# A change to a kernel

A Trainium2 kernel in raw Bass. Each change is traced through the code before it is run; then its result is given, and at the end why.

## The inputs

The reference program's inputs, by name, type and shape:

~~~text
dense_ctx: float32 [2048, 16]
ids: int32 [2048, 39]
tbl_0: float32 [1000, 16]
tbl_1: float32 [125000, 16]
tbl_2: float32 [1250, 16]
tbl_3: float32 [12500, 16]
tbl_4: float32 [125000, 16]
tbl_5: float32 [1000, 16]
tbl_6: float32 [1000, 16]
tbl_7: float32 [125000, 16]
tbl_8: float32 [1250, 16]
tbl_9: float32 [1250, 16]
tbl_10: float32 [125000, 16]
tbl_11: float32 [125000, 16]
tbl_12: float32 [1000, 16]
tbl_13: float32 [12500, 16]
tbl_14: float32 [1250, 16]
tbl_15: float32 [12500, 16]
tbl_16: float32 [1000, 16]
tbl_17: float32 [1000, 16]
tbl_18: float32 [125000, 16]
tbl_19: float32 [1000, 16]
tbl_20: float32 [125000, 16]
tbl_21: float32 [1250, 16]
tbl_22: float32 [12500, 16]
tbl_23: float32 [1250, 16]
tbl_24: float32 [125000, 16]
tbl_25: float32 [1000, 16]
tbl_26: float32 [12500, 16]
tbl_27: float32 [12500, 16]
tbl_28: float32 [1000, 16]
tbl_29: float32 [12500, 16]
tbl_30: float32 [12500, 16]
tbl_31: float32 [1000, 16]
tbl_32: float32 [125000, 16]
tbl_33: float32 [125000, 16]
tbl_34: float32 [1000, 16]
tbl_35: float32 [12500, 16]
tbl_36: float32 [12500, 16]
tbl_37: float32 [12500, 16]
tbl_38: float32 [1000, 16]
W_top1: float32 [272, 512]
b_top1: float32 [512]
W_top2: float32 [512, 256]
b_top2: float32 [256]
W_top3: float32 [256, 1]
L0_rec_w0: float32 [39, 39, 128]
L0_rec_w1: float32 [39, 64, 128]
L0_rec_w2: float32 [39, 64, 128]
L0_rec_b0: float32 [128]
L0_rec_b1: float32 [128]
L0_rec_b2: float32 [128]
~~~

## The kernel

This version passes the check below. Parts that the changes do not touch are left out, as marked.

~~~python
import numpy as np
import concourse.bass as bass
from concourse import mybir
from concourse.alu_op_type import AluOpType as ALU
from contextlib import ExitStack
BATCH, FIELDS, DIM = 2048, 39, 16
MAPS = 128
HALF = MAPS // 2
ROWS = 128
GROUPS = BATCH // ROWS
CHAN = DIM // 2
COLS = ROWS * CHAN
BANK = 512
CHUNKS = 2 * GROUPS
SHIFTS = FIELDS // 2 + 1
PER0 = 3
N0 = -(-SHIFTS // PER0)
N1 = -(-FIELDS // 2)
TILES = N1 + N0 + N1
TRIPLE = FIELDS * PER0
PERIODS = 2
FLAT = FIELDS * DIM
TURNED = -(-FLAT // 128)
PIECE = 2
PIECES = N1 // PIECE
RING0 = 4
D1, D2, D3, DENSE = 272, 512, 256, 16
CTX = 64 + DENSE
PAIRED = range(0, N1)
SQUARED = range(N1, N1 + N0)
LAST = range(N1 + N0, TILES)
PLAN = "FVFPPPFPFFDPFDVFFPFV" "FFFFFFF" "FPFFFVPFDPVFDPPDFPFV"
SPLIT, ON_DVE = "VDP", "VD"
NP, NH = 8, 4
LATE = 2
RELU0_AT, RELU1_AT, RELU2_AT = N1 + N0 - 1 + 3, N1 - 1 + 2, 3
SUB, SUB_D = 3, 2
KEEP_AT = 30
SUM01_AT, SUM2_AT = 27, 14
TURN_AT, COPY_AT, WRITE_AT, GATHER_AT = 13, 15, 16, 20
TURN0_AT, COPY0_AT, WRITE0_AT, GATHER0_AT = 26, 27, 28, 27
GATHERED_AHEAD = 20
EARLY_BLOCKS = 3
FIRST_AT = 46
BLOCKS = [range(FIELDS)[128 // DIM * q:128 // DIM * (q + 1)] for q in range(TURNED)]
OFFSET, AFTER = 3, 12
TOP_TILES, FEATS_TILES, FH_TILES = 4, 8, 12
CTX_AT = (6, 8, 12, 14, 16)
CAST_AT, W1L_AT, FEATS_AT = (36, 39), 38, 45
def layer_of(j):
    return 1 if j in PAIRED else 0 if j in SQUARED else 2
def rows_of(j):
    if j in SQUARED:
        u = j - N1
        return FIELDS * min(PER0, SHIFTS - PER0 * u)
    t = j if j in PAIRED else j - N1 - N0
    return HALF * min(2, FIELDS - 2 * t)
def stacked(j):
    return PLAN[j] == "V" and rows_of(j) == HALF
def rank(j, kinds):
    return sum(PLAN[i] in kinds for i in range(j))
def slot(j, kinds, ring):
    short = -rank(TILES, kinds) % ring
    whole = rank(TILES, kinds) - short * (ring - 1)
    assert whole >= 0
    r = rank(j, kinds)
    return r % ring if r < whole else (r - whole) % (ring - 1)
WEIGHT_ORDER = [*PAIRED, *LAST, *SQUARED]
PLAIN = [j for j in WEIGHT_ORDER if PLAN[j] == "F"]
PARTED = [j for j in WEIGHT_ORDER if PLAN[j] in SPLIT]
SQUARED_ORDER = [j for j in SQUARED if PLAN[j] == "F"] + [j for j in SQUARED if PLAN[j] in SPLIT]
PLAIN0 = sum(PLAN[j] == "F" for j in SQUARED)
PARTED0 = N0 - PLAIN0
def weight_slot(j):
    return (PLAIN if PLAN[j] == "F" else PARTED).index(j)
def pairs():
    firsts, taken = [], set()
    for j in [*PAIRED[:-2], *LAST[:-2]]:
        if j not in taken and "D" not in PLAN[j:j + 2] and slot(j + 1, PLAN, NP) == slot(j, PLAN, NP) + 1:
            firsts.append(j)
            taken |= {j, j + 1}
    return firsts
def earlier(j, kinds, ring):
    for back, upto in ((0, j), (1, TILES)):
        for i in reversed(range(upto)):
            if PLAN[i] in kinds and slot(i, kinds, ring) == slot(j, kinds, ring):
                return back, i
def gather_slots(behind):
    free = [p for p in range(behind + 1, 2 * TILES) if PLAN[p % TILES] != "P"]
    among = [p for p in free if p % TILES in SQUARED]
    rest = [p for p in free if p % TILES not in SQUARED]
    need = FIELDS - len(among)
    return sorted(among + [rest[i * len(rest) // need] for i in range(need)])
GATHERS, GATHERS0 = gather_slots(GATHER_AT), gather_slots(GATHER0_AT)
DOUBLED = pairs()
FIRST_D = [next((j for j in of if PLAN[j] == "D"), None) for of in (PAIRED, LAST)]
assert all(PLAN[j] != "D" or j + SUB_D <= of[-1] for of in (PAIRED, LAST) for j in of)
class Turn:
    def __init__(self, loop, plus):
        self.loop, self.plus = loop, plus
        self.fixed, self.odd = loop is None, plus % 2
    def shift(self, n):
        return Turn(self.loop, self.plus + n)
    def number(self):
        return self.plus
    def real(self):
        return not self.fixed or 0 <= self.plus < CHUNKS
    def count(self, per, plus):
        return self.linear(2 * per, per * self.plus + plus)
    def group(self, per, plus):
        return self.linear(per, per * (self.plus // 2) + plus)
    def linear(self, per, plus):
        return plus if self.fixed else self.loop * per + plus
def turns(engine, emit, loops=GROUPS - 1):
    for j in range(TILES):
        emit(Turn(None, -1), j)
    for p in range(2 * TILES + OFFSET):
        emit(Turn(None, p // TILES), p % TILES)
    with engine.Fori(1, loops) as g:
        for p in range(OFFSET, OFFSET + 2 * TILES):
            emit(Turn(g, p // TILES), p % TILES)
    for p in range(2 * loops * TILES + OFFSET, CHUNKS * TILES + AFTER):
        emit(Turn(None, p // TILES), p % TILES)
def build(nc, a, out):
    f32, f32r, i32 = mybir.dt.float32, mybir.dt.float32r, mybir.dt.int32
    ACT, AX = mybir.ActivationFunctionType, mybir.AxisListType
    ALL = "FVDP"
    plan_f = PLAN.count("F")
    plan_r = TILES - plan_f
    x_periods = nc.dram_tensor("x_periods", (GROUPS, PERIODS, FLAT, ROWS), f32, kind="Internal").ap()
    kept = nc.dram_tensor("features", (GROUPS, 128, 2 * ROWS), f32, kind="Internal").ap()
    ctx = ExitStack()
    with ctx:
        def sb(name, shape, dt=f32):
            return ctx.enter_context(nc.sbuf_tensor(name, shape, dt))
        def ps(name, banks):
            return ctx.enter_context(nc.psum_tensor(name, [128, banks * BANK], f32))
        def sem(name):
            return ctx.enter_context(nc.semaphore(name))
        with nc.sbuf_tensor("spread_r", [128, N1, COLS], f32r) as spread_r:
# ... lines 141 to 151 left out
        landed = sb("landed", [ROWS, FIELDS, DIM])
        x = sb("x", [128, TURNED, ROWS])
        with nc.sbuf_tensor("shifted_r", [TRIPLE, RING0, COLS], f32r) as shifted_r, \
                nc.sbuf_tensor("x_thrice_r", [TRIPLE, COLS], f32r) as x_thrice_r:
            pass
        shifted = sb("shifted", [TRIPLE, RING0, COLS])
        x_thrice = sb("x_thrice", [TRIPLE, COLS])
        direct01 = sb("direct01", [128, COLS])
# ... lines 160 to 162 left out
        with nc.sbuf_tensor("low", [128, NP, COLS], f32r) as low:
# ... lines 164 to 167 left out
        maps1, maps2 = ps("maps1", 2), ps("maps2", 2)
        sides = [maps1, maps2]
        s_const = sem("s_const")
        s_parts = sem("s_parts")
        s_plain = sem("s_plain")
        s_w0 = sem("s_w0")
        s_cast = sem("s_cast")
        s_prep = sem("s_prep")
        s_first = sem("s_first")
        s_first_g = [sem(f"s_first_g{q}") for q in range(TURNED)]
        s_first_t = sem("s_first_t")
        s_first_x = sem("s_first_x")
        s_first_w = sem("s_first_w")
        s_all = sem("s_all")
        s_ids = sem("s_ids")
        s_mark = sem("s_mark")
        s_gather = sem("s_gather")
        s_turned = sem("s_turned")
        s_x = sem("s_x")
        s_written = sem("s_written")
        s_thrice = sem("s_thrice")
        s_shifted = [sem(f"s_shifted{u}") for u in range(N0)]
        s_spread = [sem(f"s_spread{q}") for q in range(PIECES)]
        s_prod = sem("s_prod")
        s_square = sem("s_square")
# ... lines 193 to 220 left out
        def n_kind(turn, j, kinds):
            at_start = sum(PLAN[i] in kinds for i in SQUARED)
            if turn.fixed and turn.number() < 0:
                return rank(j, kinds) - rank(N1, kinds)
            if turn.fixed and turn.number() == CHUNKS - 1 and j in LAST:
                return turn.count(rank(TILES, kinds), rank(j, kinds))
            return turn.count(rank(TILES, kinds), at_start + rank(j, kinds))
        def low_done(turn, j):
            if PLAN[j] == "P":
                return s_lowp, n_kind(turn, j, "P") + 1
            return s_lowv, n_kind(turn, j, ON_DVE) + 1
        def made(turn, j):
            if PLAN[j] == "D":
                return zacc[(turn.odd + 1) % 2]
            return prod[:, slot(j, ALL, NP), :]
        def n_tile(turn, j, plus=0):
            if turn.fixed and turn.number() < 0:
                return j - N1 + plus
            missing = N0 - LATE if turn.fixed and turn.number() == CHUNKS - 1 and j in LAST else 0
            return turn.count(TILES, N0 + LATE + j - missing + plus)
        def n_late(turn, j):
            return n_tile(turn, j, LATE)
        def tail(of):
            split = [j for j in of if PLAN[j] in SPLIT]
            return split[-1] if split and split[-1] + LATE >= of[-1] else None
        def n_whole(turn, of):
            end = tail(of)
            extra = 1 + (0 if end is None else end + LATE - of[-1])
            return n_tile(turn, of[-1], extra)
        def step_back(turn, j, n):
            for _ in range(n):
                j -= 1
                if j < 0:
                    turn, j = turn.shift(-1), TILES - 1
                    if turn.fixed and turn.number() < 0:
                        return None
                if not has(turn, j):
                    return None
            return turn, j
        def n_prod(turn, j):
            return turn.count(2 * N1, j if j in PAIRED else j - N0)
        def n_square(turn, j):
            return turn.shift(1).count(N0, j - N1)
        def has(turn, j):
            if j in SQUARED:
                return turn.shift(1).real()
            return turn.real()
        def before(turn, j, kinds, ring):
            back, i = earlier(j, kinds, ring)
            then = turn.shift(-back) if back else turn
            if then.fixed and not has(then, i):
                return before(then, i, kinds, ring) if then.number() >= 0 or i in LAST else None
            return then, i
        staged = spread[:, :, :].rearrange("p t c -> p (t c)")
# ... lines 275 to 279 left out
        def mlp(parts, n):
            at[0] += n
            assert at[0] <= N1 * COLS
            return staged[0:parts, at[0] - n:at[0]], staged_r[0:parts, at[0] - n:at[0]]
        def cut(views, shape):
            return [v.rearrange("p (t n) -> p t n", t=shape) for v in views]
# ... lines 286 to 299 left out
        assert top_end <= TOP_TILES * COLS and feats_end <= FEATS_TILES * COLS and fh_end <= FH_TILES * COLS
        m_h1, m_h1l = [v[:, 0:4, :].rearrange("p s (h c) -> p (s h) c", c=BANK) for v in (prod, low)]
        m_h2 = prod[:, 4:6, :].rearrange("p s (h c) -> p (s h) c", c=BANK)
        m_y = prod[0:1, 6:8, :].rearrange("p s c -> p (s c)")
        def mlp_bank(k):
            return zacc[k % 4 // 2][:, k % 2 * BANK:(k % 2 + 1) * BANK]
        PER = BANK // ROWS
        block = ctx.enter_context(nc.Block())
        def turned_in(n):
            return maps1 if n.fixed and n.number() == 2 else maps2
        def first_bank(q):
            return q % 2 * BANK
        def square_rows(u, late):
            if late:
                return [(FIRST_FIELDS - PER0 * u, FIELDS - PER0 * u)]
            return [run for run in ((0, FIRST_FIELDS - PER0 * u), (FIELDS - PER0 * u, FIELDS)) if run[0] < run[1]]
        def thrice_rows(s, late):
            if late:
                return [run for run in ((0, s), (FIRST_FIELDS + s, FIELDS)) if run[0] < run[1]]
            return [(s, FIRST_FIELDS + s)]
        FIRST_FIELDS = len(BLOCKS[0]) * (TURNED - 1)
        EXTRA_THRICE = 16 * sum(len(thrice_rows(s, late)) for s in range(PER0) for late in (0, 1)) - 16 * PER0
        EXTRA_SHIFTED = [16 * PER0 * (len(square_rows(u, 0)) + len(square_rows(u, 1)) - 1) if u < RING0 else 0
                         for u in range(N0)]
        def chunk0(first, rows):
            flat = x_periods[0, :, :, :].rearrange("k (f d) b -> (k f) (d b)", d=DIM)
            return flat[first:first + rows, 0:COLS]
        def load_thrice0(engine, late):
            for s in range(PER0):
                for lo, hi in thrice_rows(s, late):
                    engine.dma_start(x_thrice[s * FIELDS + lo:s * FIELDS + hi, :], chunk0(FIELDS - s + lo, hi - lo)
                                     ).then_inc(s_thrice, 16)
        def load_shifted0(engine, u, late):
            for s in range(PER0):
                for lo, hi in square_rows(u, late):
                    engine.dma_start(shifted[s * FIELDS + lo:s * FIELDS + hi, u, :], chunk0(PER0 * u + lo, hi - lo)
                                     ).then_inc(s_shifted[u], 16)
        @block.sync
        def _(sp):
            ids = a["ids"]
            sp.dma_start(rows_id[:, :], ids[0:ROWS, :]).then_inc(s_first, 16)
            sp.dma_start(all_ids[:, :, :], ids.rearrange("(g p) f -> p g f", p=ROWS)).then_inc(s_all, 16)
            sp.dma_start(ident[:, :], a["ident"]).then_inc(s_const, 16)
            sp.dma_start(parts_in[:, 0:plan_r - PARTED0, :], a["w_parted"]).then_inc(s_parts, 16)
            sp.dma_start(w_plain[0:TRIPLE, plan_f - PLAIN0:plan_f, :], a["w0_ab"][:, 0:PLAIN0, :]).then_inc(s_w0, 16)
            sp.dma_start(w0_other, a["w0_ba"]).then_inc(s_w0, 16)
            if PARTED0:
                sp.dma_start(parts_in[0:TRIPLE, plan_r - PARTED0:plan_r, :], a["w0_ab"][:, PLAIN0:N0, :]).then_inc(s_w0, 16)
            sp.dma_start(w_plain[:, 0:plan_f - PLAIN0, :], a["w_plain"]).then_inc(s_plain, 16)
            sp.dma_start(bias[:, :], a["bias"]).then_inc(s_const, 16)
            sp.dma_start(small[:, :], a["small"]).then_inc(s_const, 16)
            whole = (TURNED - 1) * 128
            def group_of(n):
                return n.group(1, 0)
            def write_x(n):
                sp.wait_ge(s_x, n.group(1, 1))
                for k in range(PERIODS):
                    to = x_periods[bass.ds(group_of(n), 1), k, :, :]
                    sp.dma_start(to[:, 0:whole, :].rearrange("g (q p) b -> (g p) q b", p=128), x[:, 0:TURNED - 1, :]
                                 ).then_inc(s_written, 16)
                    sp.dma_start(to[:, whole:FLAT, :].rearrange("g p b -> (g p) b"), x[0:FLAT - whole, TURNED - 1, :]
                                 ).then_inc(s_written, 16)
            def period(n, first, rows):
                flat = x_periods[bass.ds(group_of(n), 1), :, :, :].rearrange("g k (f d) b -> (g k f) (d b)", d=DIM)
                return flat[first:first + rows, n.odd * COLS:(n.odd + 1) * COLS]
            def load_shifted(n, u):
                for s in range(rows_of(N1 + u) // FIELDS):
                    sp.dma_start(shifted[s * FIELDS:(s + 1) * FIELDS, u % RING0, :], period(n, PER0 * u, FIELDS)
                                 ).then_inc(s_shifted[u], 16)
            def load_first(n):
                if n.fixed and n.number() < 2:
                    sp.wait_ge(s_first_w, 16 * PERIODS * TURNED)
                else:
                    sp.wait_ge(s_written, n.group(32 * PERIODS, 0))
                for s in range(PER0):
                    sp.dma_start(x_thrice[s * FIELDS:(s + 1) * FIELDS, :], period(n, FIELDS - s, FIELDS)
                                 ).then_inc(s_thrice, 16)
                for u in range(RING0):
                    load_shifted(n, u)
            def load_spread(n, q):
                for h in range(2):
                    first = h * FIELDS + 2 * PIECE * q + h
                    tiles = len(range(2 * PIECE * q + h, min(FIELDS, 2 * PIECE * (q + 1)), 2))
                    src = period(n, first, 2 * tiles - 1)[0:2 * tiles - 1:2, :]
                    sp.dma_start(spread[h * HALF:(h + 1) * HALF, PIECE * q:PIECE * q + tiles, :],
                                 src.unsqueeze(0).to_broadcast([HALF, tiles, COLS])).then_inc(s_spread[q], 16)
            def write_block(q):
                rows = min(128, FLAT - 128 * q)
                if q < TURNED - 1:
                    sp.wait_ge(s_first_x, q + 1)
                else:
                    sp.wait_ge(s_x, 1)
                for k in range(PERIODS):
                    sp.dma_start(x_periods[0, k, 128 * q:128 * q + rows, :], x[0:rows, q, :]).then_inc(s_first_w, 16)
            for q in range(TURNED):
                write_block(q)
                sp.wait_ge(s_first_w, 16 * PERIODS * (q + 1))
                if q < EARLY_BLOCKS:
                    for piece in (2 * q, 2 * q + 1):
                        load_spread(Turn(None, 0), piece)
                elif q < TURNED - 1:
                    load_thrice0(sp, 0)
                    for u in range(RING0):
                        load_shifted0(sp, u, 0)
                else:
                    load_thrice0(sp, 1)
                    load_shifted0(sp, 0, 1)
            def load_context():
                sp.wait_ge(s_square, CHUNKS * N0)
                sp.dma_start(m_dense, a["dense_t"]).then_inc(s_dense, 16)
                sp.dma_start(m_w1d, a["w_top1d"]).then_inc(s_dense, 16)
            def load_top():
                sp.dma_start(m_w1, a["w_top1"]).then_inc(s_mlp, 16)
                sp.dma_start(m_w2, a["w_top2"]).then_inc(s_mlp, 16)
            def load_features(n):
                sp.wait_ge(s_kept, 16 * PER * (n + 1))
                sp.dma_start(m_feats[:, PER * n:PER * (n + 1), :, :].rearrange("p g w b -> p g (w b)"),
                             kept[PER * n:PER * (n + 1), :, :].rearrange("g p c -> p g c")).then_inc(s_feats[n], 16)
            def emit(turn, j):
                nxt, after = turn.shift(1), turn.shift(2)
                if j == (WRITE0_AT if turn.fixed and turn.number() == 0 else WRITE_AT) and not turn.odd and after.real():
                    write_x(after)
                u = j - N1 - 1 + RING0
                if RING0 <= u < N0 and nxt.real():
                    sp.wait_ge(s_square, nxt.count(N0, u - RING0 + 1))
                    load_shifted(nxt, u)
                if turn.fixed and turn.number() == -1 and j == SQUARED[-1]:
                    for q in range(2 * EARLY_BLOCKS, PIECES):
                        load_spread(nxt, q)
                if turn.fixed and turn.number() == CHUNKS - 1:
                    if j == 0:
                        load_context()
                    if j == LAST[TOP_TILES - 1] + 1:
                        sp.wait_ge(s_prod, n_prod(turn, LAST[TOP_TILES - 1]) + 1)
                        load_top()
                    if j == LAST[FEATS_TILES - 1] + 1:
                        sp.wait_ge(s_prod, n_prod(turn, LAST[FEATS_TILES - 1]) + 1)
                        for n in range(3):
                            load_features(n)
                q = (j - LAST[0]) // PIECE
                if j in LAST and (j - LAST[0]) % PIECE == PIECE - 1 and turn.real() and nxt.real():
                    sp.wait_ge(s_prod, n_prod(turn, j) + 1)
                    load_spread(nxt, q)
                if j == FIRST_AT and after.real():
# ... lines 444 to 453 left out
        def _(pool):
            tables = [a[f"tbl_{f}"] for f in range(FIELDS)]
            nc.gpsimd.memset(mark[:, :], 0.0).then_inc(s_mark, 1)
            def gather(first, last, of=None, rows=rows_id):
                for f in range(first, last):
                    nc.gpsimd.indirect_dma_start(
                        out=landed[:, f, :], out_offset=None, in_=tables[f],
                        in_offset=bass.IndirectOffsetOnAxis(ap=rows[:, f:f + 1], axis=0),
                    ).then_inc(of or s_gather, 16)
            def touch():
                nc.gpsimd.tensor_tensor(mark[:, 0:1], mark[:, 0:1], mark[:, 1:2], ALU.add).then_inc(s_mark, 1)
            def numbers(n, group):
                pool.wait_ge(s_turned, n.group(1, 0))
                pool.wait_ge(s_mark, n.group(2, -3))
                touch()
                nc.gpsimd.tensor_copy(rows_id[:, :], all_ids[:, bass.ds(group, 1), :].rearrange("p g f -> p (g f)")
                                      ).then_inc(s_ids, 1)
                pool.wait_ge(s_ids, n.group(1, -1))
                pool.wait_ge(s_mark, n.group(2, -2))
                touch()
            def low_part(turn, j):
                rows, at_ = rows_of(j), slot(j, ALL, NP)
                pool.wait_ge(s_round, n_kind(turn, j, SPLIT) + 1)
                nc.gpsimd.tensor_tensor(low[0:rows, at_, :], prod[0:rows, at_, :], high[0:rows, slot(j, SPLIT, NH), :],
                                        ALU.subtract).then_inc(s_lowp, 1)
            def gather_second(f):
                if f in BLOCKS[-1]:
                    pool.wait_ge(s_turned, 1)
                elif f % len(BLOCKS[0]) == 0:
                    pool.wait_ge(s_first_t, f // len(BLOCKS[0]) + 1)
                gather(f, f + 1, rows=all_ids[:, 1, :])
            def emit(turn, j):
                if turn.fixed and turn.number() == -1 and j == 0:
                    pool.wait_ge(s_first, 16)
                    for q, fields in enumerate(BLOCKS):
                        gather(fields[0], fields[-1] + 1, s_first_g[q])
                    pool.wait_ge(s_all, 16)
                    for f in range(GATHERED_AHEAD):
                        gather_second(f)
                if PLAN[j] == "P" and has(turn, j):
                    low_part(turn, j)
                if turn.fixed and turn.number() == 0 and GATHERED_AHEAD + j < FIELDS:
                    gather_second(GATHERED_AHEAD + j)
                if turn.fixed and turn.number() == CHUNKS - 1 and j == 0:
                    pool.wait_ge(s_square, CHUNKS * N0)
                    nc.gpsimd.memset(m_wc.bitcast(f32), 0.0)
                    nc.gpsimd.memset(m_ctx.bitcast(f32), 0.0).then_inc(s_gaps, 1)
                if turn.fixed and turn.number() == CHUNKS - 1 and j == W1L_AT:
                    pool.wait_ge(s_cast_top, 1)
                    nc.gpsimd.tensor_tensor(m_w1l, m_w1, m_w1h, ALU.subtract).then_inc(s_top, 1)
                fetched = turn.shift(3 if turn.odd else 4)
                if fetched.real() and (not turn.fixed or turn.number() >= 0):
                    begins = turn.fixed and turn.number() < 2
                    if j == (GATHER0_AT if begins else GATHER_AT) and not turn.odd:
                        numbers(fetched, fetched.group(1, 0))
                    places = GATHERS0 if begins else GATHERS
                    if turn.odd * TILES + j in places:
                        f = places.index(turn.odd * TILES + j)
                        gather(f, f + 1)
            turns(pool, emit, GROUPS - 2)
# ... lines 514 to 516 left out
        def _(act):
            def copy_block(q):
                rows = min(128, FLAT - 128 * q)
                if q < TURNED - 1:
                    act.wait_ge(s_first_t, q + 1)
                else:
                    act.wait_ge(s_turned, 1)
                nc.scalar.activation(x[0:rows, q, :], maps2[0:rows, first_bank(q):first_bank(q) + ROWS], ACT.Copy
                                     ).then_inc(s_first_x if q < TURNED - 1 else s_x, 1)
            act.wait_ge(s_parts, 16)
            parts12 = plan_r - PARTED0
            nc.scalar.activation(w_high[:, 0:parts12, :], parts_in[:, 0:parts12, :], ACT.Copy).then_inc(s_cast, 1)
            for q in range(TURNED):
                copy_block(q)
            if PARTED0:
                act.wait_ge(s_prep, 1)
                nc.scalar.activation(w_high[0:TRIPLE, parts12:plan_r, :], parts_in[0:TRIPLE, parts12:plan_r, :], ACT.Copy
                                     ).then_inc(s_cast, 1)
            act.wait_ge(s_first_w, 16 * PERIODS * TURNED)
            for u in range(1, RING0):
                load_shifted0(act, u, 1)
            def take(turn, layer):
                z = zacc[(turn.odd + {1: 0, 0: 1, 2: 0}[layer]) % 2]
                b = bias[:, layer:layer + 1]
                if layer == 2:
                    act.wait_ge(s_mm, n_whole(turn, LAST))
                    if not turn.fixed or turn.number() > 0:
                        act.wait_ge(s_sum2, turn.count(1, 0))
                    nc.scalar.activation(direct2[:, :], z[:, :], ACT.Relu, bias=b).then_inc(s_z2, 1)
                    return
                if layer == 0:
                    act.wait_ge(s_mm, n_whole(turn, SQUARED))
                    if turn.real():
                        act.wait_ge(s_prod, turn.count(2 * N1, N1))
                        act.wait_ge(s_sum01, turn.count(1, 1))
                    if turn.fixed and turn.number() == 0:
                        act.wait_ge(s_x, 2)
                    to, keep, s = maps1, HALF, s_z0
                else:
                    act.wait_ge(s_mm, n_whole(turn, PAIRED))
                    if not turn.fixed or turn.number() > 0:
                        act.wait_ge(s_prod, turn.count(2 * N1, 0))
                        act.wait_ge(s_sum01, turn.count(1, 0))
                    to, keep, s = maps2, 0, s_z1
                nc.scalar.activation(to[0:HALF, :], z[0:HALF, :], ACT.Relu, bias=b[0:HALF, :])
                nc.scalar.activation(to[HALF:128, :], z[0:HALF, :], ACT.Relu, bias=b[0:HALF, :])
                nc.scalar.activation(direct01[keep:keep + HALF, :], z[HALF:128, :], ACT.Relu,
                                     bias=b[HALF:128, :]).then_inc(s, 1)
            def copy_x(n):
                act.wait_ge(s_turned, n.group(1, 1))
                if n.fixed and n.number() < 4:
                    act.wait_ge(s_first_w, 16 * PERIODS * TURNED)
                else:
                    act.wait_ge(s_written, n.group(32 * PERIODS, -32 * PERIODS))
                whole = (TURNED - 1) * ROWS
                maps = turned_in(n)
                nc.scalar.activation(x[:, 0:TURNED - 1, :].rearrange("p q b -> p (q b)"), maps[:, 0:whole], ACT.Copy)
                nc.scalar.activation(x[0:FLAT - whole, TURNED - 1, :], maps[0:FLAT - whole, whole:whole + ROWS], ACT.Copy
                                     ).then_inc(s_x, 1)
            def cast_context(step):
                if step == 0:
                    act.wait_ge(s_dense, 32)
                    act.wait_ge(s_gaps, 1)
                if step < 4:
                    at_, cols = 32 * (step % 2), slice(step // 2 * COLS, (step // 2 + 1) * COLS)
                    nc.scalar.activation(m_ctx[at_:at_ + DENSE, cols], m_dense[:, cols], ACT.Copy).then_inc(s_dense_c, 1)
                    return
                for at_ in (0, 64):
                    last = nc.scalar.activation(m_wc[at_:at_ + DENSE, :], m_w1d, ACT.Copy)
                last.then_inc(s_wc, 1)
            def cast_top(step):
                act.wait_ge(s_mlp, 16 * MLP_LOADS)
                act.wait_ge(s_prod, n_prod(Turn(None, CHUNKS - 1), LAST[TOP_TILES - 1]) + 1)
                to, of = ((m_w1h, m_w1), (m_w2h, m_w2))[step]
                nc.scalar.activation(to, of, ACT.Copy).then_inc(s_cast_top, 1)
            def high_features(n):
                act.wait_ge(s_feats[n], 16)
                act.wait_ge(s_prod, n_prod(Turn(None, CHUNKS - 1), LAST[FH_TILES - 1]) + 1)
                nc.scalar.activation(m_fh[:, PER * n:PER * (n + 1), :, :], m_feats[:, PER * n:PER * (n + 1), :, :],
                                     ACT.Copy).then_inc(s_fh, 1)
            def emit(turn, j):
                nxt, last = turn.shift(1), turn.shift(-1)
                if turn.fixed and turn.number() == -1 and j == 0:
                    act.wait_ge(s_const, 16 * CONSTS)
                if PLAN[j] in SPLIT and has(turn, j):
# ... lines 602 to 610 left out
                    nc.scalar.activation(high[0:rows, h, :], made(turn, j)[0:rows, :], ACT.Copy
                                         ).then_inc(s_round, 1)
                if j == (COPY0_AT if turn.fixed and turn.number() == 0 else COPY_AT) and not turn.odd and turn.shift(2).real():
                    copy_x(turn.shift(2))
                if nxt.real() and j == RELU0_AT:
                    take(turn, 0)
                if j == RELU1_AT and turn.real():
                    take(turn, 1)
                if turn.fixed and turn.number() == CHUNKS - 1:
                    if j in CTX_AT:
                        cast_context(CTX_AT.index(j))
                    if j in CAST_AT:
                        cast_top(CAST_AT.index(j))
                    if j == FEATS_AT:
                        high_features(0)
                if j == RELU2_AT and last.real():
                    take(last, 2)
                if j == KEEP_AT and not turn.odd and turn.shift(-2).real():
                    done = turn.shift(-2)
                    act.wait_ge(s_feat, done.group(2, 2))
                    act.dma_start(kept[bass.ds(done.group(1, 0), 1), :, :].rearrange("g p c -> p (g c)"),
                                  feat[:, :, :].rearrange("p w b -> p (w b)")).then_inc(s_kept, 16)
            turns(act, emit)
            for k, (layer, n, m) in enumerate(MLP_STEPS):
                act.wait_ge(s_h, k + 1)
                bank = mlp_bank(k)
                if layer == 1:
# ... lines 638 to 641 left out
                    if m == 0 and n < 3:
                        high_features(n + 1)
                elif layer == 2:
                    nc.scalar.activation(m_h2[:, n % 2 * 2 + m, :], bank, ACT.Relu, bias=m_b2[:, m:m + 1]
                                         ).then_inc(s_hc, 1)
# ... lines 647 to 650 left out
        def _(dve):
            nc.vector.memset(sums[:, :, :, :], 0.0)
            dve.wait_ge(s_first_g[-1], 16 * len(BLOCKS[-1]))
            dve.wait_ge(s_w0, 16 * (3 if PARTED0 else 2))
            squares = w_plain[0:TRIPLE, plan_f - PLAIN0:plan_f, :]
# ... lines 656 to 668 left out
            def low_part(turn, j):
                rows = rows_of(j)
                whole, top = made(turn, j)[0:rows, :], high[0:rows, slot(j, SPLIT, NH), :]
                dve.wait_ge(s_round, n_kind(turn, j, SPLIT) + 1)
                to = high[HALF:128, slot(j, SPLIT, NH), :] if stacked(j) else low[0:rows, slot(j, ALL, NP), :]
                nc.vector.tensor_tensor(to, whole, top, ALU.subtract).then_inc(s_lowv, 1)
            def product(turn, j):
# ... lines 676 to 680 left out
                for was in held:
                    if stacked(was[1]):
                        dve.wait_ge(*low_done(*was))
                held = [was for was in held if not stacked(was[1])]
                if held:
                    late = {was: 0 if PLAN[was[1]] == "F" else LATE for was in held}
                    was = max(held, key=lambda w: w[0].plus * TILES + w[1] + late[w])
                    dve.wait_ge(s_mm, n_tile(*was, late[was]) + 1)
                if j == FIRST_D[0] and (not turn.fixed or turn.number() > 0):
                    dve.wait_ge(s_z2, turn.count(1, 0))
                if j == FIRST_D[1] and turn.shift(1).real():
                    dve.wait_ge(s_z0, turn.count(1, 2))
                if PLAN[j] == "D" and j not in FIRST_D:
                    dve.wait_ge(s_lowv, n_kind(turn, max(i for i in range(j) if PLAN[i] == "D"), ON_DVE) + 1)
                if j in SQUARED:
                    u, nxt = j - N1, turn.shift(1)
                    if u == 0 and turn.fixed and turn.number() == -1:
                        dve.wait_ge(s_prep, 3 if PARTED0 else 2)
                    if u == 0:
                        dve.wait_ge(s_thrice, nxt.count(16 * PER0, 16 * PER0 + EXTRA_THRICE))
                    blocks = rows // FIELDS
                    dve.wait_ge(s_shifted[u], nxt.count(16 * blocks, 16 * blocks + EXTRA_SHIFTED[u]))
                    nc.vector.tensor_tensor(to, shifted[0:rows, u % RING0, :], x_thrice[0:rows, :],
                                            ALU.mult).then_inc(s_square, 1)
                    return
                t = j if j in PAIRED else j - N1 - N0
                if j in PAIRED:
                    if t == 0:
                        dve.wait_ge(s_z0, turn.count(1, 1))
                    for i in range(t, t + count):
                        if i % PIECE == 0:
                            dve.wait_ge(s_spread[i // PIECE], turn.count(32, 32))
                elif t == 0:
                    dve.wait_ge(s_z1, turn.count(1, 1))
                maps = maps1 if j in PAIRED else maps2
# ... lines 716 to 722 left out
            def channel_sum(turn, which, step):
                src, ready, done = ((direct01, s_z1, s_sum01), (direct2, s_z2, s_sum2))[which]
                if step == 0:
                    dve.wait_ge(ready, turn.count(1, 1))
                    nc.vector.tensor_tensor(src[:, 0:COLS // 2], src[:, 0:COLS // 2], src[:, COLS // 2:COLS], ALU.add
                                            ).then_inc(s_half, 1)
                elif step == 1:
                    dve.wait_ge(s_half, turn.count(4, 2 * which + 1))
                    nc.vector.tensor_tensor(src[:, 0:2 * ROWS], src[:, 0:2 * ROWS], src[:, 2 * ROWS:4 * ROWS],
                                            ALU.add).then_inc(s_half, 1)
                else:
                    dve.wait_ge(s_half, turn.count(4, 2 * which + 2))
                    if not turn.odd and (not turn.fixed or turn.number() > 0):
                        dve.wait_ge(s_feat, turn.count(1, 0))
                    nc.vector.tensor_tensor(sums[:, which, turn.odd, :], src[:, 0:ROWS], src[:, ROWS:2 * ROWS],
                                            ALU.add).then_inc(done, 1)
            def feature(turn, which):
                dve.wait_ge((s_sum01, s_sum2)[which], turn.count(1, 1))
                if which == 0 and (not turn.fixed or turn.number() > 1):
                    dve.wait_ge(s_kept, turn.group(16, 0))
                nc.vector.tensor_tensor(feat[:, which, :],
                                        sums[:, which, 0, :], sums[:, which, 1, :], ALU.add).then_inc(s_feat, 1)
            def emit(turn, j):
                nxt, last = turn.shift(1), turn.shift(-1)
                if has(turn, j):
                    product(turn, j)
# ... lines 749 to 754 left out
                if turn.real() and turn.odd and j == SUM01_AT + 3:
                    feature(turn, 0)
                if turn.fixed and turn.number() == CHUNKS - 1 and j == SQUARED[0]:
                    low_context()
                if turn.fixed and turn.number() == CHUNKS and j == 0:
                    low_features(0)
                sum2_at = 6 if turn.fixed and turn.number() == CHUNKS else SUM2_AT
                if last.real() and 0 <= j - sum2_at < 3:
                    channel_sum(last, 1, j - sum2_at)
                if last.real() and last.odd and j == sum2_at + 3:
                    feature(last, 1)
            def low_context():
                dve.wait_ge(s_wc, 1)
                nc.vector.tensor_tensor(m_wc[32:32 + DENSE, :], m_w1d, m_wc[0:DENSE, :], ALU.subtract)
                dve.wait_ge(s_dense_c, 4)
                nc.vector.tensor_tensor(m_ctx[64:CTX, :], m_dense, m_ctx[0:DENSE, :], ALU.subtract).then_inc(s_ctx, 1)
            def low_features(n):
                dve.wait_ge(s_fh, n + 1)
                part = slice(PER * n, PER * (n + 1))
                nc.vector.tensor_tensor(m_fl[:, part, :, :], m_feats[:, part, :, :], m_fh[:, part, :, :],
                                        ALU.subtract).then_inc(s_fl, 1)
            turns(dve, emit)
# ... lines 777 to 785 left out
        def _(pe):
# ... lines 787 to 801 left out
                def mm(hf, w, x, start, stop):
                    return nc.tensor.matmul(z[:, hf * BANK:(hf + 1) * BANK], w, x[:, hf * BANK:(hf + 1) * BANK],
                                            start=start, stop=stop)
# ... lines 805 to 838 left out
            def turn_block(q, at_, maps=maps2):
                rows = min(128, FLAT - q * 128)
                flat = landed[:, :, :].rearrange("p f d -> p (f d)")
                return nc.tensor.transpose(maps[0:rows, at_:at_ + ROWS], flat[:, q * 128:q * 128 + rows],
                                           ident[:, :])
            def turn_first():
                for q in range(TURNED):
                    pe.wait_ge(s_first_g[q], 16 * len(BLOCKS[q]))
                    if q > 1:
                        pe.wait_ge(s_first_x, q - 1)
                    turn_block(q, first_bank(q)).then_inc(s_first_t if q < TURNED - 1 else s_turned, 1)
            def turn_x(n):
                pe.wait_ge(s_gather, n.group(16 * FIELDS, 0))
                if not n.fixed or n.number() > 2:
                    pe.wait_ge(s_prod, n.shift(-2).count(2 * N1, 0))
                maps = turned_in(n)
                nc.tensor.matmul(maps[:, 0:2], ident[:, :], ident[:, 0:2], start=True, stop=True)
                for q in range(TURNED):
                    done = turn_block(q, q * ROWS, maps)
                done.then_inc(s_turned, 1)
# ... lines 859 to 885 left out
            for k, (layer, n, m) in enumerate(MLP_STEPS):
# ... lines 887 to 890 left out
                if layer == 1:
                    if k == 2:
                        pe.wait_ge(s_z2, CHUNKS)
                    if m == 0:
                        pe.wait_ge(s_fl, n + 1)
# ... lines 896 to 914 left out
                else:
                    pe.wait_ge(s_hc, MLP_STEPS.index((2, n, 1)) + 1)
                    for q in range(2):
                        done = nc.tensor.matmul(bank[0:1, :], m_w3[:, q:q + 1], m_h2[:, n % 2 * 2 + q, :],
                                                start=q == 0, stop=q == 1)
                done.then_inc(s_h, 1)
CONSTS, MLP_LOADS = 3, 2
MLP_STEPS = [(layer, n, m) for layer, n in ((1, 0), (1, 1), (2, 0), (1, 2), (3, 0), (2, 1), (1, 3), (3, 1), (2, 2),
                                            (2, 3), (3, 2), (3, 3)) for m in range({1: 4, 2: 2, 3: 1}[layer])]
def laid_out(given):
    def take(name, dtype=np.float32):
        return np.asarray(given.pop(name), dtype)
    w0, flat = take("L0_rec_w0"), {1: take("L0_rec_w1").reshape(-1, MAPS), 2: take("L0_rec_w2").reshape(-1, MAPS)}
    def tile(j):
        t = j if j in PAIRED else j - LAST[0]
        rows = flat[layer_of(j)][128 * t:128 * t + rows_of(j)]
        return np.concatenate([rows, rows]) if stacked(j) else rows
# ... lines 932 to 952 left out
def kernel(**inputs):
    import concourse.bacc as _bacc
    from concourse.bass_utils import run_bass_kernel_spmd as _run
    nc = _bacc.Bacc("TRN2", target_bir_lowering=False, num_devices=1)
    arrays, args = {}, {}
    given = laid_out({name: np.ascontiguousarray(x) for name, x in inputs.items()})
    for name, x in given.items():
        arrays[f"in_{name}"] = x
        args[name] = nc.dram_tensor(f"in_{name}", x.shape, mybir.dt.from_np(x.dtype), kind="ExternalInput").ap()
    out = nc.dram_tensor("out", (BATCH, 1), mybir.dt.float32, kind="ExternalOutput").ap()
    build(nc, args, out)
    return _run(nc, [arrays], core_ids=[0]).results[0]["out"]
~~~

## The check

Each version is built for the chip and then run in the instruction-level simulator with its race detector on. The run must end, and the outputs must be finite and agree with the reference within bounds. A version can fail by a data race, a semaphore race, a deadlock, NaN or inf, wrong values, a read of memory that it has not written, or a refusal by the build. The simulator fills memory that was never written with NaN and refuses most reads of bytes that still belong to an earlier tile.

## Change 1, to the kernel above

~~~diff
--- before.py
+++ after.py
@@ -39,8 +39,8 @@
 SUM01_AT, SUM2_AT = 27, 14
 TURN_AT, COPY_AT, WRITE_AT, GATHER_AT = 13, 15, 16, 20
 TURN0_AT, COPY0_AT, WRITE0_AT, GATHER0_AT = 26, 27, 28, 27
-GATHERED_AHEAD = 20
-EARLY_BLOCKS = 3
+GATHERED_AHEAD, SECOND_AT = 25, (8, 9, 10, 12, 13, 14, 15, 18, 19, 20, 21, 22, 23, 24)
+EARLY_BLOCKS = 2
 FIRST_AT = 46
 BLOCKS = [range(FIELDS)[128 // DIM * q:128 // DIM * (q + 1)] for q in range(TURNED)]
 OFFSET, AFTER = 3, 12
@@ -177,7 +177,7 @@
         s_first_g = [sem(f"s_first_g{q}") for q in range(TURNED)]
         s_first_t = sem("s_first_t")
         s_first_x = sem("s_first_x")
-        s_first_w = sem("s_first_w")
+        s_first_w = [sem(f"s_first_w{q}") for q in range(TURNED)]
         s_all = sem("s_all")
         s_ids = sem("s_ids")
         s_mark = sem("s_mark")
@@ -309,31 +309,31 @@
             return maps1 if n.fixed and n.number() == 2 else maps2
         def first_bank(q):
             return q % 2 * BANK
-        def square_rows(u, late):
-            if late:
-                return [(FIRST_FIELDS - PER0 * u, FIELDS - PER0 * u)]
-            return [run for run in ((0, FIRST_FIELDS - PER0 * u), (FIELDS - PER0 * u, FIELDS)) if run[0] < run[1]]
-        def thrice_rows(s, late):
-            if late:
-                return [run for run in ((0, s), (FIRST_FIELDS + s, FIELDS)) if run[0] < run[1]]
-            return [(s, FIRST_FIELDS + s)]
-        FIRST_FIELDS = len(BLOCKS[0]) * (TURNED - 1)
-        EXTRA_THRICE = 16 * sum(len(thrice_rows(s, late)) for s in range(PER0) for late in (0, 1)) - 16 * PER0
-        EXTRA_SHIFTED = [16 * PER0 * (len(square_rows(u, 0)) + len(square_rows(u, 1)) - 1) if u < RING0 else 0
+        PARTS = [(0, 3 * len(BLOCKS[0])), (3 * len(BLOCKS[0]), 4 * len(BLOCKS[0])), (4 * len(BLOCKS[0]), FIELDS)]
+        def runs_of(shift, part):
+            lo, hi = PARTS[part]
+            runs = [(max(0, lo + FIELDS * k - shift), min(FIELDS, hi + FIELDS * k - shift)) for k in range(PERIODS)]
+            return [run for run in runs if run[0] < run[1]]
+        EXTRA_THRICE = 16 * sum(len(runs_of(FIELDS - s, part)) for s in range(PER0) for part in range(3)) - 16 * PER0
+        EXTRA_SHIFTED = [16 * PER0 * (sum(len(runs_of(PER0 * u, part)) for part in range(3)) - 1) if u < RING0 else 0
                          for u in range(N0)]
         def chunk0(first, rows):
             flat = x_periods[0, :, :, :].rearrange("k (f d) b -> (k f) (d b)", d=DIM)
             return flat[first:first + rows, 0:COLS]
-        def load_thrice0(engine, late):
+        def load_thrice0(engine, part):
             for s in range(PER0):
-                for lo, hi in thrice_rows(s, late):
+                for lo, hi in runs_of(FIELDS - s, part):
                     engine.dma_start(x_thrice[s * FIELDS + lo:s * FIELDS + hi, :], chunk0(FIELDS - s + lo, hi - lo)
                                      ).then_inc(s_thrice, 16)
-        def load_shifted0(engine, u, late):
+        def load_shifted0(engine, u, part):
             for s in range(PER0):
-                for lo, hi in square_rows(u, late):
+                for lo, hi in runs_of(PER0 * u, part):
                     engine.dma_start(shifted[s * FIELDS + lo:s * FIELDS + hi, u, :], chunk0(PER0 * u + lo, hi - lo)
                                      ).then_inc(s_shifted[u], 16)
+        def write_block(engine, q):
+            rows = min(128, FLAT - 128 * q)
+            for k in range(PERIODS):
+                engine.dma_start(x_periods[0, k, 128 * q:128 * q + rows, :], x[0:rows, q, :]).then_inc(s_first_w[q], 16)
         @block.sync
         def _(sp):
             ids = a["ids"]
@@ -367,9 +367,7 @@
                     sp.dma_start(shifted[s * FIELDS:(s + 1) * FIELDS, u % RING0, :], period(n, PER0 * u, FIELDS)
                                  ).then_inc(s_shifted[u], 16)
             def load_first(n):
-                if n.fixed and n.number() < 2:
-                    sp.wait_ge(s_first_w, 16 * PERIODS * TURNED)
-                else:
+                if not n.fixed or n.number() > 1:
                     sp.wait_ge(s_written, n.group(32 * PERIODS, 0))
                 for s in range(PER0):
                     sp.dma_start(x_thrice[s * FIELDS:(s + 1) * FIELDS, :], period(n, FIELDS - s, FIELDS)
@@ -383,27 +381,15 @@
                     src = period(n, first, 2 * tiles - 1)[0:2 * tiles - 1:2, :]
                     sp.dma_start(spread[h * HALF:(h + 1) * HALF, PIECE * q:PIECE * q + tiles, :],
                                  src.unsqueeze(0).to_broadcast([HALF, tiles, COLS])).then_inc(s_spread[q], 16)
-            def write_block(q):
-                rows = min(128, FLAT - 128 * q)
-                if q < TURNED - 1:
-                    sp.wait_ge(s_first_x, q + 1)
-                else:
-                    sp.wait_ge(s_x, 1)
-                for k in range(PERIODS):
-                    sp.dma_start(x_periods[0, k, 128 * q:128 * q + rows, :], x[0:rows, q, :]).then_inc(s_first_w, 16)
             for q in range(TURNED):
-                write_block(q)
-                sp.wait_ge(s_first_w, 16 * PERIODS * (q + 1))
+                sp.wait_ge(s_first_w[q], 16 * PERIODS)
                 if q < EARLY_BLOCKS:
                     for piece in (2 * q, 2 * q + 1):
                         load_spread(Turn(None, 0), piece)
-                elif q < TURNED - 1:
-                    load_thrice0(sp, 0)
-                    for u in range(RING0):
-                        load_shifted0(sp, u, 0)
                 else:
-                    load_thrice0(sp, 1)
-                    load_shifted0(sp, 0, 1)
+                    load_thrice0(sp, q - EARLY_BLOCKS)
+                    for u in range(1, RING0, 2) if q == TURNED - 1 else range(RING0):
+                        load_shifted0(sp, u, q - EARLY_BLOCKS)
             def load_context():
                 sp.wait_ge(s_square, CHUNKS * N0)
                 sp.dma_start(m_dense, a["dense_t"]).then_inc(s_dense, 16)
@@ -426,9 +412,9 @@
                 if turn.fixed and turn.number() == -1 and j == SQUARED[-1]:
                     for q in range(2 * EARLY_BLOCKS, PIECES):
                         load_spread(nxt, q)
+                if turn.fixed and turn.number() == CHUNKS - 2 and j == LAST[0]:
+                    load_context()
                 if turn.fixed and turn.number() == CHUNKS - 1:
-                    if j == 0:
-                        load_context()
                     if j == LAST[TOP_TILES - 1] + 1:
                         sp.wait_ge(s_prod, n_prod(turn, LAST[TOP_TILES - 1]) + 1)
                         load_top()
@@ -492,9 +478,9 @@
                         gather_second(f)
                 if PLAN[j] == "P" and has(turn, j):
                     low_part(turn, j)
-                if turn.fixed and turn.number() == 0 and GATHERED_AHEAD + j < FIELDS:
-                    gather_second(GATHERED_AHEAD + j)
-                if turn.fixed and turn.number() == CHUNKS - 1 and j == 0:
+                if turn.fixed and turn.number() == 0 and j in SECOND_AT:
+                    gather_second(GATHERED_AHEAD + SECOND_AT.index(j))
+                if turn.fixed and turn.number() == CHUNKS - 2 and j == LAST[0]:
                     pool.wait_ge(s_square, CHUNKS * N0)
                     nc.gpsimd.memset(m_wc.bitcast(f32), 0.0)
                     nc.gpsimd.memset(m_ctx.bitcast(f32), 0.0).then_inc(s_gaps, 1)
@@ -528,13 +514,18 @@
             nc.scalar.activation(w_high[:, 0:parts12, :], parts_in[:, 0:parts12, :], ACT.Copy).then_inc(s_cast, 1)
             for q in range(TURNED):
                 copy_block(q)
+                if q < TURNED - 1:
+                    act.wait_ge(s_first_x, q + 1)
+                else:
+                    act.wait_ge(s_x, 1)
+                write_block(act, q)
             if PARTED0:
                 act.wait_ge(s_prep, 1)
                 nc.scalar.activation(w_high[0:TRIPLE, parts12:plan_r, :], parts_in[0:TRIPLE, parts12:plan_r, :], ACT.Copy
                                      ).then_inc(s_cast, 1)
-            act.wait_ge(s_first_w, 16 * PERIODS * TURNED)
-            for u in range(1, RING0):
-                load_shifted0(act, u, 1)
+            act.wait_ge(s_first_w[-1], 16 * PERIODS)
+            for u in range(0, RING0, 2):
+                load_shifted0(act, u, 2)
             def take(turn, layer):
                 z = zacc[(turn.odd + {1: 0, 0: 1, 2: 0}[layer]) % 2]
                 b = bias[:, layer:layer + 1]
@@ -565,7 +556,8 @@
             def copy_x(n):
                 act.wait_ge(s_turned, n.group(1, 1))
                 if n.fixed and n.number() < 4:
-                    act.wait_ge(s_first_w, 16 * PERIODS * TURNED)
+                    for q in range(TURNED):
+                        act.wait_ge(s_first_w[q], 16 * PERIODS)
                 else:
                     act.wait_ge(s_written, n.group(32 * PERIODS, -32 * PERIODS))
                 whole = (TURNED - 1) * ROWS
~~~

### Trace

1. Hunks in order.
 - Constants: `GATHERED_AHEAD` 20→25, new `SECOND_AT` (14 entries), `EARLY_BLOCKS` 3→2.
 - `s_first_w` becomes one semaphore per block (5).
 - `square_rows`/`thrice_rows` become `PARTS`/`runs_of`, with new `EXTRA_THRICE` and `EXTRA_SHIFTED`; targets are `x_thrice` and `shifted`.
 - `write_block` takes an engine; it writes `x_periods[0]`.
 - `load_first` loses its wait for n<2.
 - The sync start loop loses the block writes and loads the chunk-0 squares in three parts.
 - `load_context` moves from turn 31 j=0 to turn 30 j=27 (`LAST[0]`).
 - Pool: the late second gathers go to `SECOND_AT`, and the `m_wc`/`m_ctx` memsets move to turn 30 j=27.
 - Act: it issues the block writes, loads part 2 for u=0 and 2, and `copy_x` waits five semaphores.

2. Sizes. FIELDS 39, TURNED 5, N0 7, N1 20, TILES 47, CHUNKS 32, RING0 4. BLOCKS are fields 0–7, 8–15, 16–23, 24–31, 32–38. PARTS are (0,24), (24,32), (32,39). PLAN's squared run is all F, so PARTED0 is 0.

3. Does `runs_of` cover every row of `x_thrice` once? The shift is 39−s.
 - s=0, shift 39: k=0 is empty; k=1 gives (0,24), (24,32), (32,39). Three runs.
 - s=1, shift 38: k=1 gives (1,25), (25,33), (33,39); k=0 of part 2 gives (0,1). Four runs.
 - s=2, shift 37: (2,26), (26,34), (34,39) and (0,2). Four runs.
 Eleven DMAs give 176. EXTRA_THRICE = 176−48 = 128, and the DVE waits `nxt.count(16 * PER0, 16 * PER0 + EXTRA_THRICE)` = 48+128 = 176 for turn 0. Exact.

4. Same for `shifted`. For u=0: (0,24), (24,32), (32,39), three runs. For u=1, shift 3: (0,21), (21,29), (29,36), and part 0 at k=1 gives (36,39); part 1 at k=1 would start at 60 and is dropped. u=2 gives (0,18), (18,26), (26,33), (33,39). u=3 gives (0,15), (15,23), (23,30), (30,39). Times three copies: 9·16=144 for u=0 and 12·16=192 for the others. EXTRA is 96 and 144, so the waits are 144 and 192. Source rows end at 9+39=48 of 78.

5. Is every (u, part) issued exactly once? Sync at q=2 issues part 0 for u=0..3, and at q=3 part 1 for u=0..3. At q=4, `range(1, RING0, 2)` gives u=1,3 of part 2; act's `range(0, RING0, 2)` gives u=0,2. All twelve are there, none twice, with disjoint destination rows.

6. Does each load see written DRAM? Part 0 reads fields 0–23 (either period), part 1 fields 24–31, part 2 fields 32–38. Sync has passed `sp.wait_ge(s_first_w[q], 16 * PERIODS)` for blocks 0..2, 0..3 and 0..4 respectively. Each semaphore gets two DMAs of 16, so 32 means both periods landed. Act waits only `s_first_w[-1]`; its runs, u=0 (32,39) and u=2 (26,33), both read source rows 32–38, all block 4. The narrower wait suffices.

7. Removed sync waits on `s_first_x` and `s_x`. They protected the read of `x` by the block writes, now on act. Act does `copy_block(q)`, then waits `s_first_x` ≥ q+1 (or `s_x` ≥ 1), then issues the DMA. The wait is needed because issue is not completion, and it is present. Could act waiting on itself block PE? PE needs `s_first_x` ≥ q−1 for q>1, and act needs `s_first_t` ≥ q+1; act finishes copy q before it needs transpose q+1. No cycle.

8. `x` is next overwritten by `copy_x(2)` at turn 0. For n<4 it waits all five at 32, so the block writes have finished reading.

9. `load_first(1)` drops its wait. Sync already waited all five `s_first_w[q]` in its start loop, earlier on its own stream, and block data of group 0 is never rewritten. For n≥2 the `s_written` wait remains. Its call is in left-out lines, unchanged here.

10. Spread: q=0,1 load pieces 0–3. Piece p reads fields 4p..4p+3, so pieces 2q and 2q+1 need exactly block q. Pieces 4–9 come from `range(2 * EARLY_BLOCKS, PIECES)` at turn −1, j=26, after all five blocks. The squared tiles that sync waits on before this (j=21..23, `s_square`) need no spread, so sync reaches j=26. Every piece gets 32.

11. Second gathers. Fields 0–24 are issued ahead; field 24 waits `s_first_t` ≥ 4, which the transpose of block 3 gives, so `landed` fields 24–31 have been read. Fields 25–31 follow on the same stream. `SECOND_AT` has 14 entries: 25+14=39. Field 32 is index 7, at j=18, and waits `s_turned` ≥ 1. Does the early wait for four transposes deadlock pool? From pool, PE needs only the first gathers, which pool issued before; it also needs act's copies. No.

12. Does `turn_x(2)` still get 624 on `s_gather`? Its call is left out, but `TURN0_AT` is 26 and the last second gather is at j=24. Pool's P tiles before that (j=3,4,5,7,11,17) depend on rounds of the same or earlier tiles. Group 2's `numbers` starts at j=27 with `s_turned` ≥ 2, so no group-2 increment can fill the 624.

13. Moved context work. Is turn 30 j=27 emitted as a fixed turn? With 15 loops the tail begins at 1413 = 30·47+3, so j≥3 of turn 30 is fixed; pool with 14 loops starts its tail at turn 28. Emitted once.

14. Can `s_square` ≥ 224 be met there? Turn −1 makes chunk 0, and turn 30's tiles 20–26 make chunk 31: 32·7=224. Those tiles need `shifted` u=4..6, issued by sync at j=21..23, before j=27. Pool stops at j=27 (PLAN[27] is F) having done all P tiles up to 17, which is what the reused slots at tiles ≤26 could need. Pool has no gathers left: turn 30 would fetch 34. No cycle.

15. Are the target bytes free earlier? The views' definitions of `m_dense`, `m_w1d`, `m_wc`, `m_ctx` are left out. The printed guard is `s_square`, the count of reads of `shifted` and `x_thrice`, and it is kept. Is any load of those two buffers later? `load_first` needs `after.real()`: its last is turn 29 for 31. `load_shifted` needs `nxt.real()`: its last is turn 30 j=23, consumed within the 224. What else lay between j=27 of turn 30 and j=0 of turn 31 on sync was the `s_prod` waits of the spread loads; those guard spread, which still serves turn 31 and cannot hold these views. `landed` and `x` also see no use after turn 28. Act still waits `s_dense` 32 and `s_gaps` 1.

16. Stale names: no printed line uses scalar `s_first_w`, `FIRST_FIELDS` or the old helpers. Four more semaphores leave the total well under the 256 on the core (the Trainium skill's overview page), of which some are reserved.

17. Weighing: counts, sources and orders close everywhere. The riskiest access is the early context load and memset; `s_square` ≥ 224 closes it, with the view layout unseen as the remaining doubt. Forecast: the version should pass.

Verdict before the run: it passes the check (chance of passing: 87 in 100).

### Result

The version passed the check.

## Why change 1 passed

A near version failed with a semaphore race:

~~~text
SemaphoreRace: Activation (I-1679) increments semaphore 114:s_first_w from 32 to 48 and is not ordered after SP (I-62)'s wait for it >= 32, which can be met by Activation (I-1674) (incremented it to 16), Activation (I-1675) (incremented it to 32) and also by Activation (I-1675) (incremented it to 32) and this update: on hardware the wait may pass after either.
~~~

From that version to this one:

~~~diff
--- before.py
+++ after.py
@@ -178,5 +178,5 @@
         s_first_t = sem("s_first_t")
         s_first_x = sem("s_first_x")
-        s_first_w = sem("s_first_w")
+        s_first_w = [sem(f"s_first_w{q}") for q in range(TURNED)]
         s_all = sem("s_all")
         s_ids = sem("s_ids")
@@ -334,5 +334,5 @@
             rows = min(128, FLAT - 128 * q)
             for k in range(PERIODS):
-                engine.dma_start(x_periods[0, k, 128 * q:128 * q + rows, :], x[0:rows, q, :]).then_inc(s_first_w, 16)
+                engine.dma_start(x_periods[0, k, 128 * q:128 * q + rows, :], x[0:rows, q, :]).then_inc(s_first_w[q], 16)
         @block.sync
         def _(sp):
@@ -368,7 +368,5 @@
                                  ).then_inc(s_shifted[u], 16)
             def load_first(n):
-                if n.fixed and n.number() < 2:
-                    sp.wait_ge(s_first_w, 16 * PERIODS * TURNED)
-                else:
+                if not n.fixed or n.number() > 1:
                     sp.wait_ge(s_written, n.group(32 * PERIODS, 0))
                 for s in range(PER0):
@@ -385,5 +383,5 @@
                                  src.unsqueeze(0).to_broadcast([HALF, tiles, COLS])).then_inc(s_spread[q], 16)
             for q in range(TURNED):
-                sp.wait_ge(s_first_w, 16 * PERIODS * (q + 1))
+                sp.wait_ge(s_first_w[q], 16 * PERIODS)
                 if q < EARLY_BLOCKS:
                     for piece in (2 * q, 2 * q + 1):
@@ -526,5 +524,5 @@
                 nc.scalar.activation(w_high[0:TRIPLE, parts12:plan_r, :], parts_in[0:TRIPLE, parts12:plan_r, :], ACT.Copy
                                      ).then_inc(s_cast, 1)
-            act.wait_ge(s_first_w, 16 * PERIODS * TURNED)
+            act.wait_ge(s_first_w[-1], 16 * PERIODS)
             for u in range(0, RING0, 2):
                 load_shifted0(act, u, 2)
@@ -559,5 +557,6 @@
                 act.wait_ge(s_turned, n.group(1, 1))
                 if n.fixed and n.number() < 4:
-                    act.wait_ge(s_first_w, 16 * PERIODS * TURNED)
+                    for q in range(TURNED):
+                        act.wait_ge(s_first_w[q], 16 * PERIODS)
                 else:
                     act.wait_ge(s_written, n.group(32 * PERIODS, -32 * PERIODS))
~~~

The likeliest place to break was the move of `write_block` from sync to act. Before the change, sync issued block q's two writes and then waited for `s_first_w` ≥ `16 * PERIODS * (q + 1)` before writing block q+1, so no later write could fill the count.

Act has no such stop. Between blocks it waits for `s_first_t` or `s_turned`, then `s_first_x` or `s_x`. These order the copies, not the completion of earlier DMAs.

The near version kept one `s_first_w`. Its message says SP's wait for 32 (I-62) could be met with I-1679's increment, besides I-1674 and I-1675. I-62 is likely the q=0 wait, I-1674 and I-1675 block 0's two writes, and I-1679 a write of block 1. Sync would then load spread pieces 0 and 1 from a block that has not fully landed.

The rule, from the message and the DMA page: when DMAs in flight share a semaphore, a later one's partial increments can fill an earlier wait.

Here `.then_inc(s_first_w[q], 16)` gives block q its own semaphore. Two DMAs give 32, so `sp.wait_ge(s_first_w[q], 16 * PERIODS)` asks for all that it can ever hold. The passing run agrees; no chip run is shown.

The trace in hindsight. The forecast was right. Step 6 decided it: "Each semaphore gets two DMAs of 16, so 32 means both periods landed". That is the needed reason, though the trace never said that sync's old wait between blocks was lost, and step 17 named the context load as riskiest instead. Recounted: 176 for `x_thrice`, 144 and 192 for `shifted`, 14 entries in `SECOND_AT`, 224 for `s_square`.

Step 15 rested on left-out view definitions, step 13 on sync's left-out `turns` call, and step 16's "well under the 256" on a semaphore list partly left out. The pass settles the first doubt for this run: the early context load raised no race.

To carry over. When DMA writes move to an engine that no longer waits for each batch before issuing the next, check every wait for a partial count on their shared semaphore. Where a later increment is ordered neither after the wait nor after the increments that the wait counts, give each batch its own semaphore, and wait for that batch's full total.
